# A change to a kernel

A Trainium2 kernel in raw Bass. Each change is traced through the code before it is run; then its result is given, and at the end why.

## The inputs

From the reference program:

~~~python
kernel_name = 'mk_gnn_resnorm_d2_gnn_r8_28f723'
~~~

The reference program's inputs, by name, type and shape:

~~~text
x: float32 [6250, 128]
src: int32 [100000]
dst: int32 [100000]
edge_weight: float32 [100000]
L0_gnn_W1: float32 [128, 128]
L0_gnn_b1: float32 [128]
L0_gnn_W2: float32 [256, 128]
L0_gnn_b2: float32 [128]
L0_gnn_W3: float32 [128, 128]
L0_gnn_b3: float32 [128]
L1_gnn_W: float32 [128, 128]
L1_gnn_b: float32 [128]
~~~

## The kernel

This version passes the check below. Parts that the changes do not touch are left out, as marked.

~~~python
import concourse.bass as bass
from concourse import mybir
from contextlib import ExitStack
P = 128
D = 128
N = 6250
E = 100000
H = -(-N // P)
NP = P * H
HX = -(-H // 4) * 4
GT = 4
GE = GT * P
TA = 2 * GT
PA = 98
T = PA * TA
# ... lines 16 to 18 left out
IT = G // UN
RING = 3 * UN
RB = 6
AHEAD = 4
# ... lines 23 to 34 left out
CH = 7
CN = CH * P
NORM = [8, 8, 8, 8, 8, 6, 3]
NC = len(NORM)
XL = 16
NBK = H
SL = 3
CK = 2
FR = P
K = T // CK
GK = GT // CK
SLOTS = SL * FR
KW = D + 1
RW = 400
RD = SL * KW + 1
NF = K
NX = NBK + 1
USED = (CK * P + (SL - 1) * NBK) // SL
NPAIR = (K * USED + NBK * (P - 1)) // P
PU = 20
PL = 10
PS = 5
AHEAD = 4
# ... lines 58 to 75 left out
assert sum(NORM) == H and SPLIT * CH % GT == 0 and H == CH * CH and G % UN == 0 and USED < FR and NF <= NPAIR and NPAIR + NX <= 4 * P and RR % (2 * GK) == 0 and G % SB == 0 and RING % SB == 0 and N < RELS and 0 < LASTE <= EPA and 0 < LASTN <= P
# ... lines 77 to 83 left out
def gnn_kernel(nc, x, src, dst, edge_weight, W1, b1, W2, b2, W3, b3, WL, bL, out):
    ds = bass.ds
    IOA = bass.IndirectOffsetOnAxis
    with ExitStack() as ctx:
        def sb(name, shape, dt=F32):
            return ctx.enter_context(nc.sbuf_tensor(name, shape, dt))
# ... lines 90 to 102 left out
        rel_tab = dram("rel_tab", [SL * K, P], U8)
        xw_tab = dram("xw_tab", [HX * P, D])
        ident = sb("ident", [P, P])
        after = sb("after", [P, P])
# ... lines 107 to 112 left out
        iota_f = sb("iota_f", [P, P])
        node_id = sb("node_id", [P, H])
        diff = sb("diff", [P, P])
        scratch = sb("scratch", [P, NPAIR])
# ... lines 117 to 123 left out
        step_b = sb("step_b", [WIDE, K], BF)
# ... lines 125 to 133 left out
        bias = sb("bias", [P, 3])
        bias12 = sb("bias12", [P, 1])
        bl_bc = sb("bl_bc", [P, D])
        whole = sb("whole", [P, 3 * HX * D + 8 * EPA])
# ... lines 138 to 143 left out
        norm_cols = [slice(sum(NORM[:c]), sum(NORM[:c + 1])) for c in range(NC)]
        chunk_of = [c for c in range(NC) for _ in range(NORM[c])]
# ... lines 146 to 165 left out
        blk_i = slot_t.bitcast(I32)
        rows = q_sb
        x1_sums = p_sb
        x1 = q_sb
        compact_T = [a.rearrange("p h d -> p (h d)") for a in (q_sb, x_sb)]
        tile_of = sb("tile_of", [P, H])
        tile_i = sb("tile_i", [P, H], I32)
        tile_less = sb("tile_less", [P, 2, CH, TA])
        tile_in = sb("tile_in", [P, H])
        below = sb("below", [P, H])
        start = sb("start", [P, H + 1])
        full = sb("full", [P, H])
        in_col = sb("in_col", [P, H])
        col_full = sb("col_full", [P, H])
        col_off = sb("col_off", [P, H])
# ... lines 181 to 186 stand in the diff
        shift_by = sb("shift_by", [P, H])
        eps = sb("eps", [P, 1])
        row_bc = sb("row_bc", [P, RB, 2 * GE], U8)
        win = sb("win", [P, UN, GT, D])
        oh = sb("oh", [P, 2, GE])
        junk = sb("junk", [P, GT, P])
        blk_oh = sb("blk_oh", [P, 2, GT, NBK], BF)
        third = sb("third", [P, GK * NBK])
        rows3 = sb("rows3", [P, GK, NBK + 1])
        first_b = sb("first_b", [P, 2, GK, NBK + 1], BF)
        _, picked = (scratch[:, k * GT * NBK:(k + 1) * GT * NBK].rearrange("p (t b) -> p t b", b=NBK) for k in range(2))
        many = whole[0:NX, 4 * HX * D:4 * HX * D + K]
        firsts, step_hi = (whole[0:WIDE, 4 * HX * D + k * K:4 * HX * D + (k + 1) * K] for k in (1, 2))
        lots, total, moved, passed = (whole[0:NX, 3 * HX * D + k * NPAIR:3 * HX * D + k * NPAIR + (K, K, K, NPAIR)[k]] for k in range(4))
        begin = sb("begin", [NX, 1])
# ... lines 202 to 204 left out
        acc_at = sb("acc_at", [1, NPAIR], I32)
# ... lines 206 to 208 left out
        slot_vals = sb("slot_vals", [P, SL * K, 2])
# ... lines 210 to 212 left out
        l1 = lambda at, n: whole[:, at:at + n]
        loaded = l1(2 * GT * 132, PL * RW).rearrange("p (r w) -> p r w", w=RW)
        pick = l1(HX * D, UN * CK * GK * SLOTS).rearrange("p (s j e) -> p s j e", s=UN, j=CK)
        fat = l1(0, RR * RW).rearrange("p (r w) -> p r w", w=RW)
        node_hot = l1(HX * D, PS * SL * P).rearrange("p (r q n) -> p r q n", q=SL, n=P)
        later = junk[0:WIDE, :, :].rearrange("p t d -> p (t d)").bitcast(BF)[:, 0:UN * GK * FR].rearrange("p (s c j) -> p s c j", s=UN, c=GK)
        row_at = sb("row_at", [P, K], I32)
# ... lines 220 to 222 left out
        slot_hot = l1(free0 + T * NV // 2 + ST * P // 2, ST * SL * NV // 2).bitcast(BF).rearrange("p (t q v) -> p t q v", q=SL, v=NV)
        free1 = free0 + T * NV // 2 + ST * P // 2 + ST * SL * NV // 2
# ... lines 225 to 227 left out
        q_hot = l1(free1 + 2 * T + 3 * ST, ST * SL).rearrange("p (t q) -> p t q", q=SL)
        after_l1 = 3 * HX * D + 4 * NPAIR
        comb_i, rel_i = (l1(after_l1 + k * SL * K, SL * K).bitcast(I32) for k in range(2))
        rel_f = l1(after_l1 + 2 * SL * K, SL * K)
        rel_rows = m1[:, :, :].rearrange("p a e -> p (a e)").bitcast(U8)
        far = oh[:, :, :].rearrange("p a (b d) -> p (a b) d", d=P)
        acc = q_sb
# ... lines 235 to 257 left out
        firsts_bank, step_bank = s_ps[0:WIDE, 0, 0:K], s_ps[0:WIDE, 0, 0:K]
        begin_bank, passed_bank, end_bank = s_ps[0:NX, 1, 0:1], t_ps[:, 0, 0:NPAIR], t_ps[0:1, 0, NPAIR:NPAIR + NX]
        fat_bank = [z_ps, t_ps, m1_ps]
        sum_bank = [a[:, k, 0:D] for a in (m1_ps, z_ps, t_ps) for k in range(2)][:PS]
        VALS = MANY + GK
        VG = GK * SL * NV
# ... lines 264 to 271 left out
        dve_own, counted = sem("dve_own"), sem("counted")
# ... lines 273 to 295 left out
        far_done, act_hot, out_pool = sem("far_done"), sem("act_hot"), sem("out_pool")
# ... lines 297 to 300 left out
        seg_ld = [sem(f"seg_ld{k}") for k in range(NC)]
        x1_sum, var_done, std_done, rstd_done, x1_done = map(
            sem, ("x1_sum", "var_done", "std_done", "rstd_done", "x1_done"))
        x1_late = sem("x1_late")
        res_done = sem("res_done")
# ... lines 306 to 311 left out
        pair_ld = row_ld + win_ld
        node_hot_done, sum_ps, sum_done, out_done, out_st = map(sem, ("node_hot_done", "sum_ps", "sum_done", "out_done", "out_st"))
        def grp(i, r, n=UN):
            return n * i + r
        def i_of(i, r, n=UN):
            return n // UN * i + r // UN
        def runs(i, r, n=UN):
            return not isinstance(i, int) or 0 <= n * i + r < G
        def old(i, r, n=UN):
            return not isinstance(i, int) or n * i + r >= 0
        def turn_of(i, r):
            return RING // SB * i + r // SB
        ROWS0 = [len(range(r, G, RB)) for r in range(RB)]
        WINS0 = [len(range(r, G, UN)) for r in range(UN)]
        PAIRS0 = [16 * (ROWS0[r] + (IT if r < UN else 0)) for r in range(RB)] + [16 * (GT * WINS0[r] + GK * IT) for r in range(UN)]
        def on_act(r):
# ... lines 328 to 335 stand in the diff
        node = lambda a: a.rearrange("(h p) d -> p h d", p=P)
        block = ctx.enter_context(nc.Block())
        @block.gpsimd
        def _(pool):
            nc.gpsimd.memset(ident[:], 0.0).then_inc(consts_a, 1)
            nc.gpsimd.memset(shift[:], 0.0).then_inc(consts_a, 1)
            nc.gpsimd.memset(corner[:], 0.0).then_inc(consts_a, 1)
            nc.gpsimd.memset(ones[:], 1.0).then_inc(consts_a, 1)
            nc.gpsimd.memset(eps[:], EPS).then_inc(consts_a, 1)
            nc.gpsimd.memset(three_b[:], 0.0).then_inc(consts_a, 1)
            kw = dict(allow_small_or_imprecise_dtypes=True)
            nc.gpsimd.iota(chunk_at[:], pattern=[[CN, CH]], base=0, channel_multiplier=0, **kw).then_inc(consts, 1)
            nc.gpsimd.iota(iota_n[:], pattern=[[1, CN]], base=0, channel_multiplier=0, **kw).then_inc(consts, 1)
            nc.gpsimd.iota(lasts_i[:, TA:TA + 1], pattern=[[0, 1]], base=0, channel_multiplier=TA, **kw).then_inc(consts, 1)
            nc.gpsimd.iota(node_id[:], pattern=[[P, H]], base=0, channel_multiplier=1, **kw).then_inc(consts, 1)
            nc.gpsimd.iota(iota_p[:], pattern=[[0, 1]], base=0, channel_multiplier=1, **kw).then_inc(consts, 1)
            nc.gpsimd.iota(iota_f[:], pattern=[[1, P]], base=0, channel_multiplier=0, **kw).then_inc(consts, 1)
# ... lines 353 to 357 left out
            nc.gpsimd.affine_select(out=three_b[:], in_=three_b[:], compare_op=ALU.not_equal, fill=float(SL), base=0,
# ... lines 359 to 389 left out
            for g in range(G):
                if g >= AHEAD:
                    pool.wait_ge(m1_done, g - AHEAD + 1)
                for j in range(min(GT, TF - GT * g)):
                    t = GT * g + j
                    if g < AHEAD and 0 < t and t % 2 == 0:
# ... lines 396 to 400 left out
            beats = {20: (x1_sum, 1), 24: (x1_sum, 2), 26: (rstd_done, 2), 28: (x1_sum, 3), 30: (rstd_done, 3), 36: (x1_sum, 4),
                     38: (rstd_done, 4), 44: (x1_sum, 5), 46: (rstd_done, 5)}
            for h in range(H):
                if h in beats:
                    pool.wait_ge(*beats[h])
                if h == PASSED:
                    pool.wait_ge(vals_ps, G)
                pool.indirect_dma_start(rows[:, h, :], None, seg_tab[:, :],
                                        IOA(ap=end_i[:, h:h + 1], axis=0)).then_inc(seg_ld[chunk_of[h]], 16)
            pool.wait_ge(fat_zero, 1)
            pool.wait_ge(zero_st, 16 * (NPAIR - NF + NX))
            for u in range(G // 2):
                if u + 1 < G // 2:
                    pool.wait_ge(fat_ps, 2 * GK * (u + 2))
                pool.wait_ge(at_ev, 2 * u + 2)
                pool.wait_ge(keys_done, 2 * u + 2)
# ... lines 417 to 424 stand in the diff
        @block.sync
        def _(sp):
            ev = lambda a: a[0:(PA - 1) * EPA].rearrange("(p j) -> p j", j=EPA)
            tail = lambda a: a[(PA - 1) * EPA:E].rearrange("(a j) -> a j", a=1)
            cut = 96
            sp.dma_start(dst_i[0:cut, :], ev(dst)[0:cut, :]).then_inc(dst_ld, 16)
            sp.wait_ge(pads_set, 2)
            sp.dma_start(prev_i[1:PA, :], ev(dst)[:, EPA - 1:EPA], allow_slow_non_contiguous=True).then_inc(dst_ld, 16)
            sp.dma_start(dst_i[cut:PA - 1, :], ev(dst)[cut:PA - 1, :]).then_inc(dst_ld, 16)
            sp.dma_start(dst_i[PA - 1:PA, 0:LASTE], tail(dst)).then_inc(dst_ld, 16)
            sp.wait_ge(tabs_ready, 1)
            sp.dma_start(dst_tab.rearrange("(p k) e -> p (k e)", p=PA), dst_f[:, :]).then_inc(dst_st, 16)
            sp.wait_ge(dst_st, 16)
            for k in range(1, len(x_ld) - 1):
                sp.dma_start(x_sb[:, k * XL:(k + 1) * XL, :], node(x[k * XL * P:(k + 1) * XL * P, :])).then_inc(x_ld[k], 16)
# ... lines 440 to 461 left out
            def rows1(g):
                sp.dma_start(row_bc[:, g % UN, 0:GK * SLOTS], rel_tab.rearrange("(g k) e -> g (k e)", k=GK * SL)[g:g + 1, :]
# ... lines 464 to 490 left out
            for g in range(G + LATE):
# ... lines 492 to 499 left out
                if g % 8 == 7 and NF + g // 8 < NPAIR:
                    sp.dma_start(tiles[NF + g // 8], zeros[:, :]).then_inc(zero_st, 16)
            sp.wait_ge(rel_rows_done, len(rel_banks))
            full_rows = SL * K // P
            sp.dma_start(rel_tab[0:full_rows * P, :].rearrange("(j p) e -> p j e", p=P),
                         rel_rows[:, 0:full_rows * P].rearrange("p (j e) -> p j e", e=P)).then_inc(rel_st, 16)
            sp.dma_start(rel_tab[full_rows * P:SL * K, :], rel_rows[0:SL * K - full_rows * P, full_rows * P:(full_rows + 1) * P]).then_inc(rel_st, 16)
# ... lines 507 to 541 left out
                if u + 2 < G // 2:
                    sp.wait_ge(fat_ps, 2 * GK * (u + 1))
                    sp.sem_inc(sp_waited, 1)
                    for g in (2 * u + UN, 2 * u + UN + 1):
                        chunks(g)
                if 0 < u and u + 3 < G // 2:
                    sp.wait_ge(pick_done, 2 * (u + 1) + 2)
                    for g in (2 * u + UN + 2, 2 * u + UN + 3):
                        rows1(g)
            for s in range(RS):
                sp.wait_ge(fat_st[s], 16 * GK * len(range(s, G, RS)))
            def pair_rows(i, r):
                if old(i, r - PL, PU):
                    sp.wait_ge(sum_ps, grp(i, r - PL, PU) + 1)
                    sp.sem_inc(sp_waited, 1)
# ... lines 557 to 570 stand in the diff
            sp.wait_ge(out_st, 16 * (NC + 1))
        @block.scalar
        def _(act):
            for sbuf, a in ((w1[:], W1), (w2[:], W2.rearrange("(k p) d -> p k d", p=P)), (wl[:], WL)):
                act.dma_start(sbuf, a).then_inc(wt_ld, 16)
            act.dma_start(x_sb[:, 0:XL, :], node(x[0:XL * P, :])).then_inc(x_ld[0], 16)
            for k, a in enumerate((b1, b2, b3)):
                act.dma_start(bias[:, k:k + 1], a.rearrange("(p a) -> p a", a=1)).then_inc(wt_ld, 16)
            act.wait_ge(wT_ps, 2)
            nc.scalar.activation(wT[:, :, :], z_ps[:, 0, 0:2 * D].rearrange("p (k d) -> p k d", d=D), ACT.Copy).then_inc(wT_sb, 1)
            def xT_copy(k):
                act.wait_ge(xT_ps, k + 1)
                if k >= len(xT):
                    act.wait_ge(pq_ps, 2 * (k - len(xT) + 1))
                nc.scalar.activation(xT[k % len(xT)], m1_ps[:, k % 2, :], ACT.Copy).then_inc(xT_sb, 1)
            def pq_copy(k):
                for a, to in enumerate((p_sb, q_sb)):
# ... lines 588 to 593 left out
            nc.scalar.activation(bias12[:], z_ps[:, 1, 2 * D:2 * D + 1], ACT.Identity, bias=bias[:, 1:2]).then_inc(wf_sb, 1)
# ... lines 595 to 603 left out
            def place(stage, b):
# ... lines 605 to 608 left out
                for j, h in enumerate(batch(b)):
# ... lines 610 to 620 left out
            def relu_1(i, r):
# ... lines 622 to 625 left out
                nc.scalar.activation(m1[:, s, :], m1_ps[:, s, :], ACT.Relu, bias=bias12[:]).then_inc(relu1, 1)
            def relu_2(i, r):
                s = r % 2
                act.wait_ge(z_done, grp(i, r) + 1)
                nc.scalar.activation(z_ps[:, s, :], z_ps[:, s, :], ACT.Relu, bias=bias[:, 2:3]).then_inc(relu2, 1)
# ... lines 631 to 648 left out
            with act.Fori(1, IT) as i:
# ... lines 650 to 653 left out
            def roots(n, c):
                act.wait_ge(var_done, n * NC + c + 1)
                cols = norm_cols[c]
                nc.scalar.activation(std[:, cols], mv[:, cols, 1], ACT.Sqrt, bias=eps[:]).then_inc(std_done, 1)
            def place_far(h):
                if h >= HOT_DVE + FARS:
                    act.wait_ge(act_hot, h - FARS - HOT_DVE + 1)
                nc.scalar.activation(scratch[:, h % FARS * P:(h % FARS + 1) * P], iota_f[:], ACT.Abs, bias=in_col[:, h:h + 1], scale=-1.0).then_inc(far_done, 1)
            def place_hot(h):
                act.wait_ge(far_done, h - HOT_DVE + 1)
                nc.scalar.activation(hot[h], scratch[:, h % FARS * P:(h % FARS + 1) * P], ACT.Relu, bias=1.0, scale=-1.0).then_inc(act_hot, 1)
# ... lines 665 to 675 left out
            def places_of(c):
                for b in range(NB):
                    if chunk_of[batch(b)[-1]] == c:
                        place(1, b)
            for c, cols in enumerate(norm_cols[:EARLY]):
                roots(0, c)
                act.wait_ge(rstd_done, c + 1)
                for h in range(cols.start, cols.stop):
                    last = nc.scalar.activation(x1[:, h, :], x1_sums[:, h, :], ACT.Identity, bias=shift_by[:, h:h + 1], scale=rstd[:, h:h + 1])
                last.then_inc(x1_done, 1)
            places_of(0)
            roots(0, 3)
            places_of(1)
            roots(0, 4)
            places_of(2)
            places_of(3)
            roots(0, 5)
            places_of(4)
            roots(0, 6)
# ... lines 695 to 699 left out
            def row_at_ev(i, r):
                act.wait_ge(at_ps, grp(i, r, RING) + 1)
                nc.scalar.activation(row_at[0:FR, ds(GK * grp(i, r, RING), GK)], s_ps[0:FR, r % 2, 0:GK], ACT.Identity, bias=iota_p[0:FR, :]).then_inc(at_ev, 1)
            def fat_copy(i, r):
                for c in range(GK):
# ... lines 705 to 708 left out
                    for q in range(SL):
                        last = nc.scalar.activation(fat[0:FR, k, q * KW:q * KW + D], fat_bank[r % 3][0:FR, c, q * P:(q + 1) * P], ACT.Copy,
                                                    scale=slot_cols[:, ds(2 * SL * (GK * grp(i, r, RING) + c) + 2 * q + 1, 1)])
# ... lines 712 to 718 left out
            with act.Fori(1, ITR) as i:
                for r in range(RING):
                    step1(i, r)
            for r in range(G - RING * ITR):
                step1(ITR, r)
            def key_far(i, r):
                act.wait_ge(pair_ld[r % PL], PAIRS0[r % PL] + 16 * (PU // PL * i + r // PL + 1))
                if old(i, r - PS, PU):
                    act.wait_ge(sum_ps, grp(i, r - PS, PU) + 1)
                key = SL * KW - 1
                nc.scalar.activation(far[:, r % PS, :], iota_f[:], ACT.Abs, bias=loaded[:, r % PL, key:key + 1], scale=-1.0).then_inc(far_done, 1)
            def key_hot(i, r):
                act.wait_ge(far_done, HOT_ACT + by_act(i, r) + 1)
                nc.scalar.activation(node_hot[:, r % PS, SL - 1, :], far[:, r % PS, :], ACT.Relu, bias=1.0, scale=-1.0).then_inc(act_hot, 1)
            def third_hots(i, n):
                for r in range(n + 1):
                    if r < n and on_act(r):
                        key_far(i, r)
# ... lines 737 to 753 stand in the diff
            def link(ins):
                chain[0] += 1
                ins.then_inc(dve_own, 1)
                dve.wait_ge(dve_own, chain[0])
            V = nc.vector
            V.memset(prev_i[:], -1).then_inc(pads_set, 1)
            V.memset(dst_i[96:PA, LASTE:], N).then_inc(pads_set, 1)
            V.memset(src_i[96:PA, LASTE:], N).then_inc(pads_set, 1)
            V.memset(w_a[96:PA, LASTE:], 0.0).then_inc(pads_set, 1)
            V.memset(x_sb[:, H - 1:HX, :], 0.0).then_inc(pads_set, 1)
            V.memset(zeros[:], 0.0).then_inc(pads_set, 1)
            V.memset(col_off_i[:, H:], 0)
            V.memset(ones_b[:], 1.0)
            V.memset(unit_b[:], 1.0 / P)
# ... lines 768 to 778 left out
            V.tensor_scalar(lasts_b[:, 0, :], lasts_hi[:], 64.0, None, ALU.mult)
            V.scalar_tensor_tensor(lasts_b[:, 1, :], lasts_hi[:], -64.0, lasts_i[:], ALU.mult, ALU.add)
            V.tensor_scalar(prev_c[:], chunk_at[0:PA, :], -1.0, prev_f[:], ALU.mult, ALU.add)
            link(V.tensor_scalar(last_c[:], chunk_at[0:PA, :], -1.0, dst_f[:, EPA - 1:EPA], ALU.mult, ALU.add))
            def node_partition(c):
# ... lines 784 to 787 left out
                V.scalar_tensor_tensor(node_oh[0:PA, s, 0:CN], iota_n[0:PA, :], last_c[:, c:c + 1], above[0:PA, s, 0:CN],
                                       ALU.is_le, ALU.mult).then_inc(node_oh_done, 1)
            def node_tile(c):
                cols = slice(c * CH, (c + 1) * CH)
# ... lines 792 to 794 left out
                link(V.tensor_tensor(less, found[:, :, 0:TA], node_id[:, cols].unsqueeze(2).to_broadcast([P, CH, TA]), ALU.is_lt))
                link(V.tensor_reduce(tile_in[:, cols], less, axis=AX_X, op=ALU.add))
                link(V.tensor_tensor(tile_of[:, cols], tile_in[:, cols], found[:, :, TA], ALU.add))
                V.tensor_copy(tile_i[:, cols], tile_of[:, cols]).then_inc(tile_found, 1)
# ... lines 799 to 803 left out
            V.tensor_tensor(cont[:, 1:], dst_f[:, 1:], dst_f[:, :EPA - 1], ALU.is_equal)
            link(V.tensor_tensor(cont[:, 0:1], dst_f[:, 0:1], prev_f[:], ALU.is_equal))
            V.tensor_copy(cont_u8[:], cont[:])
            link(V.tensor_scalar(opens[:], cont[:], -1.0, 1.0, ALU.mult, ALU.add))
            V.tensor_tensor_scan(cid[:], opens[:], opens[:], 0.0, ALU.add, ALU.max).then_inc(opens_done, 1)
# ... lines 809 to 811 left out
            link(V.tensor_scalar(cid_off[:], s_ps[0:PA, 0, 0:1], -1.0, None, ALU.add))
            link(V.tensor_scalar(cid[:], cid[:], cid_off[:], None, ALU.add))
# ... lines 814 to 823 left out
            V.tensor_tensor(odd, odd, opened[:, :].unsqueeze(2).to_broadcast([PA, TA // CK, P]), ALU.add).then_inc(rel_ready, 1)
            def count(c):
# ... lines 826 to 829 left out
                for h in range(CH):
                    n = c * CH + h
                    last = V.tensor_scalar(above[:, c % 2, h * P:(h + 1) * P], edge_rows[k][:, h, :], node_id[:, n:n + 1], None,
                                           ALU.is_lt, ALU.add, accum_out=below[:, n:n + 1])
                last.then_inc(counted, 1)
            def places(n, a, b, known):
                new = slice((0, SPLIT * CH + CH)[n], known)
                cols = slice(a, b)
                dve.wait_ge(counted, -(-known // CH))
                V.scalar_tensor_tensor(start[:, new], tile_of[:, new], float(P), below[:, new], ALU.mult, ALU.add).then_inc(start_done, 1)
                dve.wait_ge(start_next, n + 1)
                V.tensor_tensor(full[:, cols], end_ps[:, cols], start[:, cols], ALU.is_gt).then_inc(full_done, 1)
                V.tensor_scalar(end_i[:, cols], end_ps[:, cols], -1.0, 0.0, ALU.add, ALU.max)
                dve.wait_ge(full_sum, n + 1)
                link(V.tensor_copy(col_full[:, cols], col_full_ps[:, cols]))
                link(V.tensor_tensor_scan(col_off[:, cols], col_full[:, cols], col_full[:, cols], col_off[:, a - 1:a] if a else 0.0, ALU.add, ALU.max))
                V.tensor_tensor(col_off_i[:, cols], col_off[:, cols], col_full[:, cols], ALU.subtract)
                link(V.scalar_tensor_tensor(in_col[:, cols], in_col_ps[:, cols], 1.0, full[:, cols], ALU.add, ALU.mult))
                V.tensor_scalar(in_col[:, cols], in_col[:, cols], -1.0, None, ALU.add).then_inc(places_done, 1)
                dve.wait_ge(places_done, n + 1)
            def one_hots(columns):
                for h in columns:
                    V.tensor_scalar(hot[h], iota_f[:], in_col[:, h:h + 1], None, ALU.is_equal).then_inc(hot_done, 1)
# ... lines 853 to 869 left out
            def one_hot(i, r):
# ... lines 871 to 874 left out
                V.tensor_scalar(oh[:, s, :], row_bc[:, r % RB, 0:GE], iota_p[:], None, ALU.is_equal).then_inc(oh_done, 1)
            def block_hot(i, r):
# ... lines 877 to 879 left out
                V.tensor_tensor(blk_oh[:, s, :, :], iota_f[:, 0:NBK].unsqueeze(1).to_broadcast([P, GT, NBK]),
                                blk_t[:, ds(GT * grp(i, r, RING), GT)].unsqueeze(2).to_broadcast([P, GT, NBK]), ALU.is_equal).then_inc(blk_done, 1)
            def rows_of(i, r):
                s = r % 2
                dve.wait_ge(slot_ps, grp(i, r, RING) + 1)
                V.tensor_scalar(third[:], s_ps[:, s, COUNT:COUNT + GK * NBK], THIRD, ROUND, ALU.mult, ALU.add).then_inc(slot_step, 1)
            def firsts_of(i, r):
# ... lines 887 to 893 left out
                V.tensor_tensor_scan(first_b[:, r % 2, :, :].rearrange("p c b -> p (c b)"), keep[:, :, :].rearrange("p c b -> p (c b)"),
                                     rows3[:, :, :].rearrange("p c b -> p (c b)"), 0.0, ALU.mult, ALU.add).then_inc(first_done, 1)
            def slots_of(i, r):
                s = r % 2
                dve.wait_ge(occ_ps, grp(i, r, RING) + 1)
                V.tensor_tensor(picked[:, :, :], s_ps[:, s, 0:GT * NBK].rearrange("p (t b) -> p t b", b=NBK), blk_oh[:, s, :, :], ALU.mult).then_inc(slot_step, 1)
                dve.wait_ge(slot_step, SLOT_STEPS * grp(i, r, RING) + SLOT_STEPS)
                V.tensor_reduce(slot_t[:, ds(GT * grp(i, r, RING), GT)], picked[:, :, :], axis=AX_X, op=ALU.add).then_inc(slot_done, 1)
            def values_split(part):
                w_hi, w_mid = vals[:, :, 3], vals[:, :, 4]
                if part == 0:
                    dve.wait_ge(p_ps, HX // GT)
                    link(V.tensor_scalar(src_hi[:], src_ti[:, 0:T], 8, None, ALU.logical_shift_right))
                    V.tensor_scalar(vals[:, :, 0], rel_t[:], float(RELS), None, ALU.mult)
                if part == 1:
                    V.tensor_scalar(vals[:, :, 1], src_hi[:], 256.0, None, ALU.mult)
                    link(V.scalar_tensor_tensor(vals[:, :, 2], src_hi[:], -256.0, src_ti[:, 0:T], ALU.mult, ALU.add))
# ... lines 911 to 918 left out
            def slot_thirds(i, r):
                dve.wait_ge(slot_done, grp(i, r, RING) + SB)
                V.tensor_scalar(slot_third[:], batch_of_slots(i, r), -1.0, THIRD, ALU.add, ALU.mult).then_inc(perm_step, 1)
            def slot_rows(i, r):
                dve.wait_ge(perm_step, PERM_STEPS * turn_of(i, r) + 1)
                V.tensor_scalar(slot_row[:], slot_third[:], ROUND, ROUND, ALU.add, ALU.subtract).then_inc(perm_step, 1)
            def slot_columns(i, r):
                dve.wait_ge(perm_step, PERM_STEPS * turn_of(i, r) + 2)
                V.scalar_tensor_tensor(slot_q[:], slot_row[:], -float(SL), batch_of_slots(i, r), ALU.mult, ALU.add).then_inc(perm_step, 1)
            def slot_hots(i, r):
                dve.wait_ge(perm_step, PERM_STEPS * turn_of(i, r) + 3)
                V.tensor_tensor(q_hot[:, :, :], iota_f[:, 0:SL].unsqueeze(1).to_broadcast([P, ST, SL]),
                                slot_q[:, :].unsqueeze(2).to_broadcast([P, ST, SL]), ALU.is_equal).then_inc(perm_step, 1)
            def slot_values(i, r):
# ... lines 933 to 935 left out
                V.tensor_tensor(slot_hot[:, :, :, :], vals[:, ds(ST * turn_of(i, r), ST), :].unsqueeze(2).to_broadcast([P, ST, SL, NV]),
                                q_hot[:, :, :].unsqueeze(3).to_broadcast([P, ST, SL, NV]), ALU.mult)
            def group_rows(i, r):
# ... lines 939 to 941 left out
                V.tensor_tensor(row_hot[:, GT * k:GT * (k + 1), :], iota_f[:, :].unsqueeze(1).to_broadcast([P, GT, P]),
                                slot_row[:, GT * k:GT * (k + 1)].unsqueeze(2).to_broadcast([P, GT, P]), ALU.is_equal).then_inc(perm_ready, 1)
            def values_sum(i, r, s):
                dve.wait_ge(vals_ps, grp(i, r, RING) + SB - 1 + s)
                of_turn = slot_cols[:, ds(2 * SL * GK * SB * turn_of(i, r), 2 * SL * GK * SB)]
                V.tensor_reduce(of_turn.rearrange("p (m s c) -> p m s c", s=2, c=2 * SL * GK)[:, :, s, :],
                                vals_of(s).rearrange("p (m c v) -> p m c v", m=SB // 2, v=NV // 2), axis=AX_X, op=ALU.add).then_inc(vals_in, 1)
            def turns(i, r):
                return r % SB == 0 and runs(i, r, RING)
            def scan(i, r):
# ... lines 952 to 959 left out
                V.tensor_tensor_scan(run[:, s, :], row_bc[:, r % RB, GE:2 * GE], z_ps[:, s, :], first, ALU.mult, ALU.max).then_inc(run_done, 1)
# ... lines 961 to 1009 left out
            with dve.Fori(1, ITR) as i:
# ... lines 1011 to 1020 left out
            def moments(c, v):
                for h in range(NORM[c]):
                    last = V.bn_stats(part[:, c % 2, h, :], v[:, h, :])
                link(last)
                for h in range(NORM[c]):
                    last = V.bn_aggr(mv[:, norm_cols[c].start + h, :], part[:, c % 2, h, :])
                last.then_inc(var_done, 1)
            def scales(n, c):
                cols = norm_cols[c]
                dve.wait_ge(std_done, n * NC + c + 1)
                link(V.reciprocal(rstd[:, cols], std[:, cols]))
                V.scalar_tensor_tensor(shift_by[:, cols], mv[:, cols, 0], -1.0, rstd[:, cols], ALU.mult, ALU.mult).then_inc(rstd_done, 1)
# ... lines 1033 to 1035 left out
            link(V.tensor_scalar(many[:], many[:], 1.0, THIRD, ALU.add, ALU.mult))
            V.tensor_scalar(lots[:], many[:], ROUND, ROUND, ALU.add, ALU.subtract).then_inc(lots_done, 1)
# ... lines 1038 to 1041 left out
            link(V.tensor_scalar(moved[:], firsts_bank[0:NX], -1.0, float(FR), ALU.mult, ALU.add))
            link(V.scalar_tensor_tensor(lots[:], moved[:], is_last[0:NX, :], lots[:], ALU.mult, ALU.max))
            link(V.tensor_tensor_scan(total[:], lots[:], lots[:], 0.0, ALU.add, ALU.max))
            link(V.tensor_scalar(last_f[:], total[:, K - 1:K], float(FR - 1), None, ALU.add))
# ... lines 1046 to 1048 left out
            link(V.tensor_tensor(moved[:], lots[:], firsts[0:NX], ALU.add))
# ... lines 1050 to 1052 left out
            link(V.tensor_scalar(begin[:], begin_bank, float(FR), None, ALU.mult))
            V.tensor_scalar(moved[:], moved[:], begin[:, :], None, ALU.add).then_inc(moved_done, 1)
            V.tensor_tensor(turn[:], begin_bank, last_f[:], ALU.add).then_inc(turn_done, 1)
            dve.wait_ge(turn_done, 1)
            V.tensor_scalar(passed[:], iota_n[0:NX, 0:NPAIR], turn[:, :], None, ALU.is_ge).then_inc(turn_done, 1)
# ... lines 1058 to 1065 left out
            link(V.tensor_scalar(step_hi[:], step_bank, 1.0 / 256.0, ROUND, ALU.mult, ALU.add))
            link(V.tensor_scalar(step_hi[:], step_hi[:], ROUND, 256.0, ALU.subtract, ALU.mult))
# ... lines 1068 to 1070 left out
            V.tensor_scalar(acc_at[:], passed_bank[0:1, :], float(NBK - 1), float(P), ALU.min, ALU.mult)
            V.tensor_scalar(end_at[:], end_bank, -1.0, 0.0, ALU.add, ALU.max).then_inc(pairs_done, 1)
            for k, bank in enumerate(rel_banks):
                dve.wait_ge(rel_ps, k + 1)
                n = min(GE, -(-SL * K // P) * P - k * GE)
                V.tensor_copy(rel_rows[:, k * GE:k * GE + n], bank[:, 0:n]).then_inc(rel_rows_done, 1)
            for c, cols in enumerate(norm_cols):
                dve.wait_ge(seg_ld[c], 16 * NORM[c])
                for h in range(cols.start, cols.stop):
                    last = V.scalar_tensor_tensor(x1_sums[:, h, :], rows[:, h, :], full[:, h:h + 1], x_sb[:, h, :], ALU.mult, ALU.add)
                last.then_inc(x1_sum, 1)
                dve.wait_ge(x1_sum, c + 1)
                moments(c, x1_sums[:, cols, :])
                scales(0, c)
                if c >= EARLY:
                    dve.wait_ge(rstd_done, c + 1)
                    for h in range(cols.start, cols.stop):
                        last = V.tensor_scalar(x1[:, h, :], x1_sums[:, h, :], rstd[:, h:h + 1], shift_by[:, h:h + 1], ALU.mult, ALU.add)
                    last.then_inc(x1_late, 1)
            def picks(i, r):
# ... lines 1091 to 1094 left out
                for j in range(CK):
                    last = V.tensor_scalar(pick[:, s, j, :], row_bc[:, s, 0:GK * SLOTS], node_id[:, j:j + 1], None, ALU.is_equal)
                last.then_inc(pick_done, 1)
            def later_blocks(i, r):
# ... lines 1099 to 1101 left out
                V.tensor_tensor(later[:, s, :, :], iota_f[0:WIDE, 0:FR].unsqueeze(1).to_broadcast([WIDE, GK, FR]),
                                firsts[:, ds(GK * grp(i, r, RING), GK)].unsqueeze(2).to_broadcast([WIDE, GK, FR]), ALU.is_ge).then_inc(later_done, 1)
            def keys(i, r):
# ... lines 1105 to 1107 left out
                V.tensor_copy(fat[:, k:k + GK, 0:SL * KW].rearrange("p c (q w) -> p c q w", w=KW)[:, :, :, D],
                              slot_cols[:, ds(2 * SL * GK * grp(i, r, RING), 2 * SL * GK)].rearrange("p (c q v) -> p c q v", q=SL, v=2)[:, :, :, 0]
# ... lines 1110 to 1116 left out
            def bias_added(c):
                cols = norm_cols[c]
                V.tensor_tensor(acc[:, cols, :], acc[:, cols, :], bl_bc[:, :].unsqueeze(1).to_broadcast([P, NORM[c], D]), ALU.add).then_inc(res_done, 1)
            dve.wait_ge(x1_done, EARLY)
            dve.wait_ge(x1_late, NC - EARLY)
# ... lines 1122 to 1131 left out
            V.memset(fat[:, :, SL * KW:], 0.0).then_inc(fat_zero, 1)
            for r in range(LATE):
                keys(0, r)
            for r in range(UN, RING):
                step1(0, r)
                if r < UN + UN:
                    bias_added(r - UN)
            with dve.Fori(1, ITR) as i:
                for r in range(RING):
                    step1(i, r)
            for r in range(G - RING * ITR + LATE):
                step1(ITR, r)
            for c in range(UN, NC):
                bias_added(c)
            dve.wait_ge(res_done, NC)
            def pair_hot(i, r):
                dve.wait_ge(pair_ld[r % PL], PAIRS0[r % PL] + 16 * (PU // PL * i + r // PL + 1))
# ... lines 1149 to 1154 stand in the diff
            def pair_add(i, r, at):
                dve.wait_ge(sum_ps, grp(i, r, PU) + 1)
                if old(i, r - 1, PU):
                    dve.wait_ge(sum_done, grp(i, r, PU))
                V.tensor_tensor(acc_cols[:, ds(at, D)], acc_cols[:, ds(at, D)], sum_bank[r % PS], ALU.add).then_inc(sum_done, 1)
            def blocks_at(first, n):
                _, at = nc.values_load_multi_w_load_instructions(
                    acc_at[0:1, ds(first, n)], engines=bass.OrderedEngineSet([mybir.EngineType.DVE]), min_val=0, max_val=(NBK - 1) * D,
                    skip_runtime_bounds_check_because="a pair's block of nodes is one of the 49")
                return at
            def pairs(i, n, ahead):
                at = blocks_at(PU * i, n)
                for r in range(n):
                    if r + AHEAD < n + ahead:
                        pair_hot(i, r + AHEAD)
                    pair_add(i, r, at[r])
            dve.wait_ge(fat_ps, K)
# ... lines 1172 to 1186 stand in the diff
            pe.wait_ge(consts, CONSTS)
            def node_lasts(c):
                pe.wait_ge(node_oh_done, c + 1)
                if c >= 2:
                    pe.wait_ge(tile_found, c - 1)
                for h in range(CH):
                    for a in range(2):
                        last = mm(lasts_v(c)[:, h, :], lhsT=node_oh[0:PA, c % 2, h * P:(h + 1) * P], rhs=lasts_b[:, a, :], start=a == 0, stop=a == 1)
                last.then_inc(lasts_ps, 1)
            def x_transposed(k):
                if k * GT % XL == 0:
                    pe.wait_ge(x_ld[k * GT // XL], 16)
                if k >= 2:
                    pe.wait_ge(xT_sb, k - 1)
                for j in range(GT):
# ... lines 1202 to 1226 left out
            mm(z_ps[:, 1, 2 * D:2 * D + 1], lhsT=w2[:, 0, :], rhs=bias[:, 0:1], start=True, stop=True).then_inc(wf_ps, 1)
# ... lines 1228 to 1255 left out
            def place(stage, b):
# ... lines 1257 to 1265 left out
                for j, h in enumerate(batch(b)):
# ... lines 1267 to 1287 left out
            def values(i, r):
                k, s = r % SB, r % 2
                behind = grp(i, r + PERM_LAG - 2, RING) + 1
                if isinstance(i, int):
# ... lines 1292 to 1327 left out
            def gathered(i, r):
                s = r % 2
                pads = GT * G - TF if isinstance(i, int) and grp(i, r, RING) == G - 1 else 0
# ... lines 1331 to 1364 left out
            with pe.Fori(1, ITR) as i:
# ... lines 1366 to 1386 left out
            for k, bank in enumerate(rel_banks):
                for a in range(k * GE, min((k + 1) * GE, SL * K), P):
                    n = min(P, SL * K - a)
# ... lines 1390 to 1392 left out
            for b in range(NB):
                c = chunk_of[batch(b)[-1]]
# ... lines 1395 to 1415 left out
            def fat_rows(i, r):
                pe.wait_ge(pick_done, grp(i, r, RING) + 1)
                pe.wait_ge(win_ld[r % UN], 16 * (GT * WINS0[r % UN] + GK * (i_of(i, r, RING) + 1)))
                for c in range(GK):
                    if old(i, r - 3, RING):
                        pe.wait_ge(fat_ev, GK * grp(i, r - 3, RING) + c + 1)
                    for q in range(SL):
                        for j in range(CK):
                            last = mm(fat_bank[r % 3][0:FR, c, q * P:(q + 1) * P], lhsT=pick[:, r % UN, j, (c * SL + q) * FR:(c * SL + q + 1) * FR],
                                      rhs=win[:, r % UN, CK * c + j, :], start=j == 0, stop=j == CK - 1)
                    last.then_inc(fat_ps, 1)
            def step1(i, r):
                rows_at(i, r)
                fat_rows(i, r)
            pe.wait_ge(step_done, 1)
            pe.wait_ge(xw_even, (HX // GT + 1) // 2)
            pe.wait_ge(xw_odd, HX // GT // 2)
            for r in range(RING):
                step1(0, r)
            with pe.Fori(1, ITR) as i:
                for r in range(RING):
                    step1(i, r)
            for r in range(G - RING * ITR):
                step1(ITR, r)
            def pair_sum(i, r):
                pe.wait_ge(node_hot_done, grp(i, r, PU) + 1)
# ... lines 1442 to 1447 stand in the diff
                last.then_inc(sum_ps, 1)
# ... lines 1449 to 1459 stand in the diff
    import numpy as np
    import concourse.bacc as bacc
    from concourse.bass_utils import run_bass_kernel_spmd
    nc = bacc.Bacc("TRN2", target_bir_lowering=False, num_devices=1)
    arrays, args = {}, []
    for name in _INS:
        a = np.ascontiguousarray(inputs[name])
        arrays[f"in_{name}_dram"] = a
        args.append(nc.dram_tensor(f"in_{name}_dram", a.shape, mybir.dt.from_np(a.dtype), kind="ExternalInput").ap())
    out = nc.dram_tensor("out_dram", (N, D), F32, kind="ExternalOutput").ap()
    gnn_kernel(nc, *args, out)
    r = run_bass_kernel_spmd(nc, [arrays], core_ids=[0])
    return r.results[0]["out_dram"]
~~~

## The check

Each version is built for the chip and then run in the instruction-level simulator with its race detector on. The run must end, and the outputs must be finite and agree with the reference within bounds. A version can fail by a data race, a semaphore race, a deadlock, NaN or inf, wrong values, a read of memory that it has not written, or a refusal by the build. The simulator fills memory that was never written with NaN and refuses most reads of bytes that still belong to an earlier tile.

## Change 1, to the kernel above

~~~diff
--- before.py
+++ after.py
@@ -181,6 +181,7 @@
         col_off_i = sb("col_off_i", [P, HX], I32)
         end_i = sb("end_i", [P, H], I32)
         part = sb("part", [P, 2, max(NORM), 6])
+        part_end = sb("part_end", [P, H, 6])
         mv = sb("mv", [P, H, 2])
         std = sb("std", [P, H])
         rstd = sb("rstd", [P, H])
@@ -328,8 +329,16 @@
             return r % 4 != 3
         def by_act(i, r):
             return sum(map(on_act, range(PU))) * i + sum(map(on_act, range(r)))
-        by_pool = lambda cols: range((cols.start + cols.stop + 1) // 2, cols.stop)
-        by_scalar = lambda cols: range(cols.start, by_pool(cols).start)
+        by_vector = lambda cols: range(cols.start, (cols.start + cols.stop) // 2)
+        by_pool = lambda cols: range((by_vector(cols).stop + cols.stop + 1) // 2, cols.stop)
+        by_scalar = lambda cols: range(by_vector(cols).stop, by_pool(cols).start)
+        def final(b):
+            return (K * USED + (P - 1) * (b + 1)) // P - 1
+        TURNS = final(0) // PU
+        ENDS = NPAIR - PU * TURNS
+        chunk_final = [final(cols.stop - 1) for cols in norm_cols]
+        def on_pool(i):
+            return isinstance(i, int) and i == TURNS
         def batch(b):
             return range(b * GT, min(H, (b + 1) * GT))
         tiles = tab.rearrange("(f p) w -> f p w", p=P)
@@ -417,8 +426,14 @@
                 for k in range(2 * GK * u, 2 * GK * (u + 1)):
                     pool.wait_ge(fat_ev, k + 1)
                     pool.indirect_dma_start(tab[:, :], IOA(ap=row_at[0:FR, k:k + 1], axis=0), fat[0:FR, k % RR, :], None).then_inc(fat_st[k // GK % RS], 16)
+            for r in range(ENDS):
+                pool.wait_ge(pair_ld[r % PL], PAIRS0[r % PL] + 16 * (PU // PL * TURNS + r // PL + 1))
+                pool.wait_ge(sum_ps, grp(TURNS, r - PS, PU) + 1)
+                nc.gpsimd.tensor_scalar(node_hot[:, r % PS, 1, :], iota_f[:], loaded[:, r % PL, KW + D:KW + D + 1], None, ALU.is_equal).then_inc(out_pool, 1)
             for c, cols in enumerate(norm_cols):
                 pool.wait_ge(rstd_done, NC + c + 1)
+                if c == 0:
+                    pool.wait_ge(sum_done, NPAIR)
                 for k in by_pool(cols):
                     last = nc.gpsimd.tensor_scalar(acc[:, k, :], acc[:, k, :], rstd[:, k:k + 1], shift_by[:, k:k + 1], ALU.mult, ALU.add)
                 last.then_inc(out_pool, 1)
@@ -557,14 +572,15 @@
                 sp.dma_start(loaded[:, r % PL, 0:RD], tiles[ds(grp(i, r, PU), 1)].rearrange("a p w -> (a p) w")[:, 0:RD]).then_inc(pair_ld[r % PL], 16)
             for r in range(PU):
                 pair_rows(0, r)
-            with sp.Fori(1, NPAIR // PU) as i:
+            with sp.Fori(1, TURNS) as i:
                 for r in range(PU):
                     pair_rows(i, r)
-            for r in range(NPAIR % PU):
-                pair_rows(NPAIR // PU, r)
+            for r in range(ENDS):
+                pair_rows(TURNS, r)
             for c, cols in enumerate(norm_cols):
                 sp.wait_ge(out_done, c + 1)
-                sp.wait_ge(out_pool, c + 1)
+                sp.wait_ge(out_pool, ENDS + c + 1)
+                sp.wait_ge(res_done, NC + c + 1)
                 end = min(cols.stop, H - 1)
                 sp.dma_start(node(out[cols.start * P:end * P, :]), acc[:, cols.start:end, :]).then_inc(out_st, 16)
             sp.dma_start(out[(H - 1) * P:N, :], acc[0:LASTN, H - 1, :]).then_inc(out_st, 16)
@@ -737,17 +753,25 @@
                     if r > 0 and on_act(r - 1):
                         key_hot(i, r - 1)
             third_hots(0, PU)
-            with act.Fori(1, NPAIR // PU) as i:
+            with act.Fori(1, TURNS) as i:
                 third_hots(i, PU)
-            third_hots(NPAIR // PU, NPAIR % PU)
-            for c in range(NC + 1):
-                if c < NC:
+            for r in range(ENDS + 1):
+                if r < ENDS and on_act(r):
+                    key_far(TURNS, r)
+                if r > 0 and on_act(r - 1):
+                    key_hot(TURNS, r - 1)
+                for c in range(NC):
+                    if chunk_final[c] + 3 == PU * TURNS + r:
+                        roots(1, c)
+            for c in range(NC):
+                if chunk_final[c] + 3 > NPAIR:
                     roots(1, c)
-                if c >= 1:
-                    act.wait_ge(rstd_done, NC + c)
-                    for k in by_scalar(norm_cols[c - 1]):
-                        last = nc.scalar.activation(acc[:, k, :], acc[:, k, :], ACT.Identity, bias=shift_by[:, k:k + 1], scale=rstd[:, k:k + 1])
-                    last.then_inc(out_done, 1)
+                act.wait_ge(rstd_done, NC + c + 1)
+                if c == 0:
+                    act.wait_ge(sum_done, NPAIR)
+                for k in by_scalar(norm_cols[c]):
+                    last = nc.scalar.activation(acc[:, k, :], acc[:, k, :], ACT.Identity, bias=shift_by[:, k:k + 1], scale=rstd[:, k:k + 1])
+                last.then_inc(out_done, 1)
         @block.vector
         def _(dve):
             chain = [0]
@@ -1149,6 +1173,10 @@
                 if old(i, r - PS, PU):
                     dve.wait_ge(sum_ps, grp(i, r - PS, PU) + 1)
                 n = SL - on_act(r)
+                if on_pool(i):
+                    if n == SL:
+                        V.tensor_scalar(node_hot[:, r % PS, SL - 1, :], iota_f[:], loaded[:, r % PL, SL * KW - 1:SL * KW], None, ALU.is_equal)
+                    n = 1
                 V.tensor_tensor(node_hot[:, r % PS, 0:n, :], iota_f[:, :].unsqueeze(1).to_broadcast([P, n, P]),
                                 loaded[:, r % PL, 0:n * KW].rearrange("p (q w) -> p q w", w=KW)[:, :, D:KW].to_broadcast([P, n, P]),
                                 ALU.is_equal).then_inc(node_hot_done, 1)
@@ -1172,15 +1200,41 @@
             for r in range(AHEAD):
                 pair_hot(0, r)
             pairs(0, PU, AHEAD)
-            with dve.Fori(1, NPAIR // PU) as i:
+            with dve.Fori(1, TURNS) as i:
                 pairs(i, PU, AHEAD)
-            pairs(NPAIR // PU, NPAIR % PU, 0)
-            dve.wait_ge(sum_done, NPAIR)
-            for c in range(NC + 1):
-                if c < NC:
-                    moments(c, acc[:, norm_cols[c], :])
-                if c >= 1:
-                    scales(1, c - 1)
+            stats_at = {}
+            def block_stats(b):
+                chain[0] += 1
+                stats_at[b] = chain[0]
+                V.bn_stats(part_end[:, b, :], acc[:, b, :]).then_inc(dve_own, 1)
+            def block_moments(b):
+                dve.wait_ge(dve_own, stats_at[b])
+                last = V.bn_aggr(mv[:, b, :], part_end[:, b, :])
+                if b + 1 == norm_cols[chunk_of[b]].stop:
+                    last.then_inc(var_done, 1)
+            for r in range(ENDS + 6):
+                p = PU * TURNS + r
+                if r % PU == 0 and r < ENDS:
+                    at = blocks_at(p, min(PU, ENDS - r))
+                if r + AHEAD < ENDS:
+                    pair_hot(TURNS, r + AHEAD)
+                if r < ENDS:
+                    pair_add(TURNS, r, at[r % PU])
+                if r == ENDS:
+                    dve.wait_ge(sum_done, NPAIR)
+                for b in range(H):
+                    if final(b) + 1 == p:
+                        block_stats(b)
+                    if final(b) + 2 == p:
+                        block_moments(b)
+                for c in range(NC):
+                    if chunk_final[c] + 5 == p:
+                        scales(1, c)
+            for c, cols in enumerate(norm_cols):
+                dve.wait_ge(rstd_done, NC + c + 1)
+                for k in by_vector(cols):
+                    last = V.tensor_scalar(acc[:, k, :], acc[:, k, :], rstd[:, k:k + 1], shift_by[:, k:k + 1], ALU.mult, ALU.add)
+                last.then_inc(res_done, 1)
         @block.tensor
         def _(pe):
             mm = nc.tensor.matmul
@@ -1442,6 +1496,8 @@
                 if old(i, r - PS, PU):
                     pe.wait_ge(sum_done, grp(i, r - PS, PU) + 1)
                 for q in range(SL):
+                    if q == 1 and on_pool(i):
+                        pe.wait_ge(out_pool, r + 1)
                     if q == SL - 1 and on_act(r):
                         pe.wait_ge(act_hot, HOT_ACT + by_act(i, r) + 1)
                     last = mm(sum_bank[r % PS], lhsT=node_hot[:, r % PS, q, :], rhs=loaded[:, r % PL, q * KW:q * KW + D], start=q == 0, stop=q == SL - 1)
@@ -1449,11 +1505,11 @@
             pe.wait_ge(fat_ev, K)
             for r in range(PU):
                 pair_sum(0, r)
-            with pe.Fori(1, NPAIR // PU) as i:
+            with pe.Fori(1, TURNS) as i:
                 for r in range(PU):
                     pair_sum(i, r)
-            for r in range(NPAIR % PU):
-                pair_sum(NPAIR // PU, r)
+            for r in range(ENDS):
+                pair_sum(TURNS, r)
 _INS = ["x", "src", "dst", "edge_weight", "L0_gnn_W1", "L0_gnn_b1", "L0_gnn_W2", "L0_gnn_b2", "L0_gnn_W3", "L0_gnn_b3",
         "L1_gnn_W", "L1_gnn_b"]
 def kernel(**inputs):
~~~

### Trace

1. Hunks in order.
- `part_end` is a new SBUF buffer [P, H, 6], 1176 bytes per partition.
- `by_vector`, `by_pool` and `by_scalar` resplit the columns. `final`, `TURNS`, `ENDS`, `chunk_final` and `on_pool` are new.
- gpsimd: `ENDS` one-hots into `node_hot[:, r % PS, 1, :]`, incrementing `out_pool`, plus a wait on `sum_done`.
- sync: trip counts change. The store waits for `out_pool` at `ENDS + c + 1` and for `res_done` at `NC + c + 1`.
- scalar: trip counts change and `roots(1, c)` moves into the tail.
- vector: `pair_hot` gets an `on_pool` branch; the tail interleaves `block_stats`, `block_moments` and `scales`; a vector share of the final scaling is added.
- tensor: `out_pool` wait before q == 1, and trip counts.

2. Numbers. H = 49, and T = 98*8 = 784 gives K = 392. USED = (256 + 98)//3 = 118. NPAIR = (46256 + 6223)//128 = 409. final(0) = 46383//128 - 1 = 361, so TURNS = 18 and ENDS = 49. `chunk_final` = 368, 376, 384, 392, 400, 406, 408.

3. Is `final(b)` a sound bound on the last pair that adds into block b? Blocks 0..b hold at most K*USED rows, and each is padded by at most 127. That is the formula of NPAIR cut to a prefix. Pairs past the end are clamped by `ALU.min` with `NBK - 1` and land on block 48, whose final is 408, the last pair. The bound holds on the printed lines.

4. Load ring in the tail. `pair_rows(18, r)` for r to 48 gives tile 360 + r, and slot r % 10 continues because 20 is a multiple of 10. The consumer waits for `PAIRS0 + 16 * (2*18 + r//10 + 1)`, which for r = 48 is 16*41 past the base; slot 8 has received pairs 8, 18, ..., 408, which is 41. `by_act` continues too: 20 % 4 == 0, so `on_act(r)` stays in phase. Counts agree.

5. Pool operands: iota_f, loaded and node_hot are all SBUF, fp32, and start at partition 0. Nothing touches PSUM, so they are legal there.

6. Who writes `node_hot` for pairs 360 to 408? Pool runs `for r in range(ENDS)`, so it writes slice 1 for every one of them, starting with pair 360. Vector writes it in `pair_hot`, where `on_pool(i)` cuts n to 1. The tail calls `pair_hot(TURNS, r + AHEAD)` with r from 0, so its first pair is 364. Which call makes pairs 360 to 363?

7. They come from `pairs(i, PU, AHEAD)` inside `dve.Fori(1, TURNS)`. The guard `r + AHEAD < n + ahead` is r + 4 < 24, so r = 16..19 call `pair_hot(i, 20..23)`. On the last trip i = 17, these are pairs 360, 361, 362, 363. There i is a loop value, not a Python int, so `on_pool(i)` is False and n stays `SL - on_act(r)`: 2 for r = 20, 21, 22 and 3 for r = 23. Vector therefore writes `node_hot[:, 0, 0:2, :]` for pair 360, slice 1 included.

8. Is the Pool write of the same bytes ordered with it? For pair 360 Pool waits `pair_ld[0]` at PAIRS0 + 16*37 and `sum_ps` at grp(18, -5) + 1 = 356. Vector waits `pair_ld[0]` at PAIRS0 + 16*(2*17 + 2 + 1), the same 16*37, and `sum_ps` at 20*17 + 15 + 1 = 356. Both are released by the same events. Pool does not wait for `node_hot_done`, and no printed line on vector waits for `out_pool`. Pool's earlier waits (`fat_ev`, `fat_ps`, `at_ev`, `keys_done`) lie before the pair phase, so they order nothing here.

9. Does the tensor engine settle it? It waits for `node_hot_done` at 361, then for `out_pool` at 1 before q == 1. Its read comes after both writes, yet the writes stay unordered with each other. The same holds for pairs 361, 362 and 363, in slots 1, 2 and 3. Both writers store the same one-hot from the same key, `loaded[..., KW + D]`, so values agree. It is still two engines writing the same SBUF bytes without an edge.

10. Deadlock in the tail? Chunk 0: scalar issues `roots(1, 0)` at p = 371, after key_hot of 370. Vector's `block_moments(7)` at p = 370 needs pair_add 370, hence only hots to 370. `scales` at 373 follows. Chunk 5 has 406 + 3 = 409, which is r = 49 and inside `range(ENDS + 1)`. Chunk 6 has 411 > 409 and is taken by the second loop, while its scales at 413 is r = 53 < 55. No cycle shows.

11. Statistics: `block_stats(b)` at final(b) + 1 follows `pair_add`, which waits `sum_done` at p, or at r == ENDS the wait for `sum_done` at NPAIR, so adds 0..p-1 have landed. `block_moments` waits for its own `stats_at[b]`. All scaling of `acc` waits for `rstd_done` and, on Pool and scalar, for `sum_done` at NPAIR; vector has waited for it at r == ENDS. For the three-column chunk the shares are 46, 47 and 48, none empty. The store waits for all three engines.

12. Weighing: the one fault found is the double write of slice 1 for pairs 360 to 363, unordered on every schedule. Values would survive and nothing hangs, so the race detector should be what stops this version. The left-out lines could only rescue it by an edge between vector and Pool, and none belongs to the printed ends of both loops. The forecast is a data race on `node_hot`.

Verdict before the run: it fails with a data race (chance of passing: 5 in 100).

### Result

The version failed with a data race.

~~~text
RaceCondition: Single-core race (core 0)
WRITE(whole) without proper synchronization with prior op WRITE(whole) which is Pool instruction #1300, but this WRITE is only synchronized with Pool instructions through #27.
Prior Instruction I-4828 :  PL TensorScalarPtr wait:S[sum_ps]>=356 out=[dt.float32@whole_set+6784:[[28160, 128], [1, 128]]] in=[dt.float32@iota_f_set:[[128, 128], [1, 128]], dt.float32@whole_set+1313:[[28160, 128], [1, 1]]] op0=AluOpType.is_equal reverse0=False op1=AluOpType.bypass reverse1=False apply_transpose=False is_tensor_scalar_addr=False is_scalar_tensor_tensor=False is_tensor_tensor_scan=False negate_second_output=False  update:S[out_pool]++1
Current Instruction I-21402 : DVE TensorTensor wait:S[sum_ps]>=R[DVE_tmp_21383] out=[dt.float32@whole_set+6656:[[28160, 128], [1, 256]]] in=[dt.float32@iota_f_set:[[128, 128], [0, 2], [1, 128]], dt.float32@whole_set+1184:[[28160, 128], [129, 2], [0, 128]]] op=AluOpType.is_equal  update:S[node_hot_done]++1
  F
~~~

## Trying a fix

Steps 7 to 9 found this. Pool's `sum_ps>=356` makes it pair 360: its output at 6784 is the second slice of the vector write, 6656 plus 128, and both read key 1313, or 1184 plus 129. Pool must leave pairs 360 to 363 to vector.

~~~diff
--- before.py
+++ after.py
@@ -427,5 +427,5 @@
                     pool.wait_ge(fat_ev, k + 1)
                     pool.indirect_dma_start(tab[:, :], IOA(ap=row_at[0:FR, k:k + 1], axis=0), fat[0:FR, k % RR, :], None).then_inc(fat_st[k // GK % RS], 16)
-            for r in range(ENDS):
+            for r in range(AHEAD, ENDS):
                 pool.wait_ge(pair_ld[r % PL], PAIRS0[r % PL] + 16 * (PU // PL * TURNS + r // PL + 1))
                 pool.wait_ge(sum_ps, grp(TURNS, r - PS, PU) + 1)
@@ -580,5 +580,5 @@
             for c, cols in enumerate(norm_cols):
                 sp.wait_ge(out_done, c + 1)
-                sp.wait_ge(out_pool, ENDS + c + 1)
+                sp.wait_ge(out_pool, ENDS - AHEAD + c + 1)
                 sp.wait_ge(res_done, NC + c + 1)
                 end = min(cols.stop, H - 1)
@@ -1497,6 +1497,6 @@
                     pe.wait_ge(sum_done, grp(i, r - PS, PU) + 1)
                 for q in range(SL):
-                    if q == 1 and on_pool(i):
-                        pe.wait_ge(out_pool, r + 1)
+                    if q == 1 and on_pool(i) and r >= AHEAD:
+                        pe.wait_ge(out_pool, r - AHEAD + 1)
                     if q == SL - 1 and on_act(r):
                         pe.wait_ge(act_hot, HOT_ACT + by_act(i, r) + 1)
~~~

Vector alone now writes slice 1 through pair 363, and Pool starts at 364, after `sum_ps` reaches 360 and so after the reader of vector's pair 359. Pool makes 45 one-hots, and both waits on `out_pool` drop by `AHEAD`, so a miscount would hang or release a store early. The main remaining risk is a second race in the new tail, in its statistics or final scaling, which this failure hid. Chance of passing: 83 in 100.

The patched version passed the check.

The pass confirms that one writer per slice 1 removes the race and that the shifted `out_pool` counts let the run end with right values; the patched version was not run on a chip. The three hunks were run only together. The patch cures the fault and gives up Pool's one-hots for four pairs, which vector was already making; the remaining 45 stay on Pool. The second race that the forecast feared did not appear.

## Why change 1 failed

The deciding rule comes from the message: two engines' writes of the same bytes need an ordering edge, even if the data are equal. Before the change vector was the only writer of slice 1, so no other engine's write of it had to be ordered with these.

On a chip the failing version should give the same values (not run). Both engines compare `iota_f` with the same key, and the matmul that reads slice 1 waits for `node_hot_done` and for `out_pool`, so both writes have completed. By the code, only the checker objects.

The trace in hindsight. The forecast of the trace was right. Steps 7 and 8 decided it and hold.

Step 3 leans on left-out lines for how rows are laid out in blocks. The race stopped the failing version before its tail of statistics and scaling was judged. The patched version keeps that tail, and its pass settles the doubts of steps 3, 10 and 11 in the simulator, for the inputs of the check.

To carry over. When a loop's tail hands part of a buffer to another engine, and the producer runs `AHEAD` steps in front, count which tail items the last loop trip already makes. Either start the new writer after them and lower its consumer's wait and every later count on its semaphore by their number, or keep the last trip from writing that part, or order the two writes.
